# A change to a kernel

A Trainium2 kernel in raw Bass. Each change is traced through the code before it is run; then its result is given, and at the end why.

## The kernel

This version passes the check below. Parts that the changes do not touch are left out, as marked.

~~~python
from contextlib import ExitStack
import numpy as np
import concourse.bass as bass
from concourse import mybir
F32 = mybir.dt.float32
I32 = mybir.dt.int32
F32R = mybir.dt.float32r
ALU = mybir.AluOpType
ACT = mybir.ActivationFunctionType
AX = mybir.AxisListType
ds = bass.ds
P = 128
BATCH, SEQ, C = 2, 1024, 256
NT = BATCH * SEQ // P
KC = C // P
NE, FF = 4, 1024
KF = FF // P
MT = NT + NE - 1
LOADS = MT + 2
QT = 512
ROUNDS = BATCH * SEQ // QT
NBLK, BS, KS = 128, 64, 16
NROW = SEQ // BS
TAPS = KS // 2
XW = C + KS
SUPERS = 4
MACROS = 2 * SUPERS
BW = KS * BS // 2
MW = 2 * BW
TRASH = MACROS * TAPS * 2
RING = 4
TH_X, TH_W, SC_W = 0.33, 0.2, 0.6
EPS = 1e-5
UNIT = 12
EXPS = 6
STATE = 5
RP = 6
def col_of(i):
    b, half, m = i // 8, (i % 8) // 4, i % 4
    return (2 * half + b) * QT + m * P
def build(nc, x, w_rvk, w_out, decay, first, w_r, b_r, w_g, w_u, w_d, blocks, cols, rows, w_t, rram, out):
    x_v = x.rearrange("(i p) c -> p i c", p=P)
    out_v = out.rearrange("(i p) c -> p i c", p=P)
    slots_x = nc.dram_tensor("slots_x", (LOADS * P, C), F32).ap()
    slots_y = nc.dram_tensor("slots_y", (MT * P, C), F32).ap()
    with ExitStack() as ctx:
        place = {}
        def sb(name, shape, dt=F32):
            place[name] = -(-nc.sbuf_base // 32) * 32
            return ctx.enter_context(nc.sbuf_tensor(name, shape, dt))
        def over(name, base, first_col, cols_):
            return nc.alloc_sbuf_tensor_at(name, [P, cols_], F32R, offset=place[base] + 4 * first_col)[:, :]
        def bank(name):
            return ctx.enter_context(nc.psum_tensor(name, [P, 512], F32))
        def sem(name):
            return ctx.enter_context(nc.semaphore(name))
# ... lines 57 to 64 left out
        at = 0
        def part(cols_):
            nonlocal at
            at += cols_
            assert at <= NE * per_e
            return big[:, at - cols_:at]
        xc = part(NT * XW).rearrange("p (b i u) -> p b i u", b=BATCH, i=NROW // 2)
        yg_at = at
        yg = part(NT * C).rearrange("p (i c) -> p i c", i=NT)
        tr = sb("tr", [P, KC, NT * P])
        acc_cols = MACROS * MW
        acc = sb("acc", [P, acc_cols + MW])
        x_in = big[:, 0:NT * C].rearrange("p (i c) -> p i c", i=NT)
        xn = big[:, per_e:per_e + NT * C].rearrange("p (i c) -> p i c", i=NT)
        acc_runs = acc[:, :].rearrange("p (g o) -> p g o", o=BS)
        acc_slots = acc[:, 0:acc_cols].rearrange("p (g w) -> p g w", g=MACROS)
        ring = sb("ring", [P, RING, BW])
        w2 = [w.rearrange("p (h j m) -> p h j m", h=2, j=TAPS)
              for w in (kvr0[:, :, :, :, :].rearrange("p a c q t -> p (a c q t)")[:, 0:2 * MW],
                        ring[:, :, :].rearrange("p n w -> p (n w)"), acc[:, 0:2 * MW], acc[:, 2 * MW:4 * MW])]
        spare = part(MW).rearrange("p (h j o) -> p h j o", h=2, j=TAPS)
        halved = part(2 * MW).rearrange("p (h j q o) -> p h j q o", h=2, j=TAPS, q=2)
        wk = big[:, NE * per_e:]
        opq = wk[:, per_r:per_r + STATE * (QT + 1)].rearrange("p (a t) -> p a t", a=STATE)
        o0 = per_r + STATE * (QT + 1)
        b1, b2 = (wk[:, o0 + n * QT:o0 + (n + 1) * QT] for n in range(2))
        b3 = opq[:, 1, 1:QT + 1]
        x1 = wk[:, 0:NT * C].rearrange("p (i c) -> p i c", i=NT)
        x1_rows = x1.rearrange("p (b r) c -> p b r c", b=BATCH)
        o1 = NT * C
        wout_sb = wk[:, o1:o1 + KC * C].rearrange("p (k c) -> p k c", k=KC)
        wt_sb = wk[:, o1 + 512:o1 + 1024].rearrange("p (k c) -> p k c", k=KC)
        rr_sb = wk[:, o1 + 1024:o1 + 1536].rearrange("p (k c) -> p k c", k=KC)
# ... lines 98 to 115 left out
        before = th[:, 0, 0:P]
        after = h[:, 0:P]
# ... lines 118 to 135 left out
        srow_i = sb("srow_i", [P, MACROS], I32)
# ... lines 137 to 143 left out
        mv = sb("mv", [P, NT, 2])
        ve = sb("ve", [P, NT])
        eps = sb("eps", [P, 1])
# ... lines 147 to 189 left out
        py = bank("py")
# ... lines 191 to 194 left out
        eight = four + pt + [py, pr]
# ... lines 196 to 240 left out
        s_y = sem("s_y")
# ... lines 242 to 250 left out
        s_l1 = sem("s_l1")
        s_gy = [sem(f"s_gy{n}") for n in range(4)]
        s_zz = sem("s_zz")
        s_at = sem("s_at")
        s_e = sem("s_e")
        s_a1 = sem("s_a1")
        s_v1 = sem("s_v1")
        s_q0 = sem("s_q0")
        s_q2 = sem("s_q2")
        s_q1 = sem("s_q1")
        s_nm = sem("s_nm")
        s_ln = sem("s_ln")
        s_lo = sem("s_lo")
        s_xq = sem("s_xq")
        s_w1 = sem("s_w1")
        s_qt = sem("s_qt")
        s_qe = sem("s_qe")
        s_f = sem("s_f")
        s_fa = sem("s_fa")
        s_z1 = sem("s_z1")
        s_za = sem("s_za")
        s_sd2 = sem("s_sd2")
        s_sm = sem("s_sm")
        s_ws = [sem(f"s_ws{n}") for n in range(SUPERS)]
        s_sp = sem("s_sp")
        s_sv = sem("s_sv")
        s_o = sem("s_o")
        block = ctx.enter_context(nc.Block())
        N_CONST = 19
        WARM_UP = 12
        E3_TURN = 22
        MID = 8
        CHUNKS = 12
        X_TURN = 29
        EXPS_AT = 19
        SCALED_AT = EXPS_AT + 3
        SOFTMAX_AT = 6
        N_SMALL = 7
        def stepper(s):
            count = [0]
            def step(eng, ins):
                ins.then_inc(s, 1)
                count[0] += 1
                eng.wait_ge(s, count[0])
            return step
        E3_TILE = 9
        ROUND_TILES = 4
        LOOP = 2
        TAIL = LOOP + ROUND_TILES * (ROUNDS - 1)
        MAYBE = MT - 2
        def rest(eng, tile_, finish):
            used = eng.value_load(used_i[0:1, 0:1], min_val=NT, max_val=MT)
            def from_(s):
                if s == MT:
                    return finish(s - 1)
                with eng.If(used > s):
                    tile_(s)
                    from_(s + 1)
                with eng.If(used < s + 1):
                    finish(s - 1)
            from_(MAYBE)
        def skip_counts(eng, pairs_):
            for s_, now, _ in pairs_:
                eng.wait_ge(s_, now)
            for s_, _, more in pairs_:
                eng.sem_inc(s_, more)
        @block.sync
        def _(sp):
            def load_x(n):
                sp.dma_start(x_in[:, 4 * n:4 * n + 4, :], x_v[:, 4 * n:4 * n + 4, :]).then_inc(s_x[n], 16)
# ... lines 321 to 336 left out
            sp.dma_start(slots_y[MAYBE * P:MT * P, :].rearrange("(i p) c -> p i c", p=P),
                         zero.unsqueeze(1).to_broadcast([P, MT - MAYBE, C])).then_inc(s_zf, 16)
            def load_part(e, part_):
                w = big[:, e * per_e:(e + 1) * per_e]
                to = (w[:, 0:up_at], w[:, up_at:down_at], w[:, down_at:])[part_]
                from_ = (w_g, w_u, w_d)[part_][e]
                sp.dma_start(to.rearrange("p (k f) -> p k f", k=KF if part_ == 2 else KC),
                             from_.rearrange("(k p) f -> p k f", p=P)).then_inc(s_we[e], 16)
            def load_chunk(e, part_, q):
                w = big[:, e * per_e:(e + 1) * per_e]
                if part_ == 2:
                    to = w[:, down_at + q * 2 * C:down_at + (q + 1) * 2 * C].rearrange("p (k c) -> p k c", k=2)
                    from_ = w_d[e, q * 2 * P:(q + 1) * 2 * P, :].rearrange("(k p) c -> p k c", p=P)
                else:
                    k, at_ = q // 2, q % 2 * (FF // 2)
                    to = w[:, (up_at if part_ else 0) + k * FF + at_:][:, 0:FF // 2]
                    from_ = (w_u if part_ else w_g)[e, k * P:(k + 1) * P, at_:at_ + FF // 2]
                sp.dma_start(to, from_).then_inc(s_we[e], 16)
            def expert_here(e):
                sp.wait_ge(s_we[e], 16 * (CHUNKS if e else 3))
                sp.sem_inc(s_wt, 1)
            for n in range(RING):
# ... lines 359 to 365 left out
            def refill(n, slot):
                sp.wait_ge(s_ba, n - RING + 1)
                one = blocks[n:n + 1] if isinstance(n, int) else blocks[ds(n, 1)]
                sp.dma_start(ring[:, slot, :], one.rearrange("a p w -> p (a w)")).then_inc(s_bk[slot], 16)
            def refills_with(e, first_turn):
                for m in range(CHUNKS):
                    refill(RING * first_turn + m, m % RING)
                    load_chunk(e, m // 4, m % 4)
            def refills(a_, b_):
                with sp.Fori(a_, b_) as i:
                    for n in range(RING):
                        refill(RING * i + n, n)
# ... lines 378 to 393 left out
            for q in range(4):
                refill(RING * X_TURN + q, q)
                sp.dma_start(x1[:, 4 * q:4 * q + 4, :], x_v[:, 4 * q:4 * q + 4, :]).then_inc(s_l1, 16)
            for q, (to, from_) in enumerate(((wout_sb, w_out), (wt_sb, w_t), (rr_sb, rram))):
                refill(RING * X_TURN + RING + q, q)
                sp.dma_start(to, from_.rearrange("(k p) c -> p k c", p=P)).then_inc(s_l1, 16)
            refill(RING * X_TURN + RING + 3, 3)
            refills(X_TURN + 2, full)
            for n in range(full * RING, NBLK):
                refill(n, n % RING)
            sp.wait_ge(s_ba, NBLK)
            for s in range(SUPERS):
                if s == 2:
                    for n in range(2):
                        sp.wait_ge(s_ws[n], 64)
                for half in range(2):
                    for col in range(2):
                        sp.dma_start(w2[s][64 * col:64 * col + 64, half, :, :].rearrange("p j m -> p (j m)"),
                                     acc_slots[64 * half:64 * half + 64, 2 * s + col, :]).then_inc(s_ws[s], 16)
            sp.wait_ge(s_cv, 1)
            many = sp.value_load(pairs_i[0:1, 0:1], min_val=0, max_val=NBLK)
            with sp.If(many > SUPERS):
                sp.wait_ge(s_y, MT)
                with sp.Fori(0, NBLK) as n:
                    sp.wait_ge(s_sp, n + 1)
                    for col in range(2):
                        sp.dma_start(spare[64 * col:64 * col + 64, :, :, :].rearrange("p h j o -> p h (j o)"),
                                     blocks[ds(n, 1)].rearrange("a (h p) w -> (a p) h w", h=2)).then_inc(s_sd2, 16)
            for n in range(NT // 2):
                sp.wait_ge(s_fa, 2 * n + 2)
# ... lines 424 to 426 left out
        def _(g):
            step = stepper(s_k)
            step(g, g.memset(zero, 0.0))
            step(g, g.memset(eps[:, :], EPS))
            step(g, g.memset(ones[:, :], 1.0))
            step(g, g.memset(ident[:, :], 0.0))
# ... lines 433 to 459 left out
            for c in range(KC):
                whole, hi, lo = (w.rearrange("p k (d c n) -> p k d c n", d=3, c=KC)[:, :, :, c, :]
                                 for w in (wrvk_sb, w_hi, w_lo))
                g.tensor_copy(hi, whole).then_inc(s_wh, 1)
                g.wait_ge(s_wh, 2 + c)
                g.tensor_tensor(lo, whole, hi.bitcast(F32), ALU.subtract).then_inc(s_w2, 1)
            g.memset(acc[:, :], 0.0).then_inc(s_az, 1)
            g.wait_ge(s_pi, 1)
            g.wait_ge(s_xo, NT)
            g.wait_ge(s_zf, 32)
            for i in range(NT):
                g.indirect_dma_start(out=slots_x, out_offset=bass.IndirectOffsetOnAxis(ap=pos_i[:, i:i + 1], axis=0),
                                     in_=xn[:, i, :], in_offset=None).then_inc(s_sc, 16)
            g.wait_ge(s_cv, 1)
            g.wait_ge(s_az, 1)
            def add_block(n, place, turn, first_add=False):
                slot = g.value_load(slot_i[0:1, ds(n, 1)], min_val=0, max_val=TRASH)
                g.wait_ge(s_bk[place], 16 * turn)
                if not first_add:
                    g.wait_ge(s_ba, n)
                a = acc_runs[:, ds(slot, TAPS, 2), :]
                g.tensor_tensor(a, a, ring[:, place, :].rearrange("p (j o) -> p j o", j=TAPS), ALU.add)\
                    .then_inc(s_ba, 1)
            for n in range(RING):
                add_block(n, n, 1, first_add=n == 0)
            with g.Fori(1, NBLK // RING) as i:
                for n in range(RING):
                    add_block(RING * i + n, n, i + 1)
            for n in range(NBLK // RING * RING, NBLK):
                add_block(n, n % RING, n // RING + 1)
            g.wait_ge(s_y, MT)
            for n in range(2):
                g.wait_ge(s_ys[n], 16 * ((MT + 1 - n) // 2 + 1))
            for i in range(NT):
                if i == 4:
                    g.memset(xc[:, :, :, 0:KS - 1], 0.0).then_inc(s_zz, 1)
                g.indirect_dma_start(out=yg[:, i, :], out_offset=None, in_=slots_y,
                                     in_offset=bass.IndirectOffsetOnAxis(ap=pos_i[:, i:i + 1], axis=0))\
                    .then_inc(s_gy[i // 4], 16)
        @block.scalar
        def _(a):
            def high(n):
                a.wait_ge(s_tp, n + 1)
                a.activation(x_hi[:, :, col_of(2 * n):col_of(2 * n) + 2 * P].rearrange("p k (t n) -> p k t n", t=2),
                             turned[n % 3][:, :].rearrange("p (t k n) -> p k t n", t=2, k=KC), ACT.Copy)\
                    .then_inc(s_ta, 1)
            def deviation(m):
                a.wait_ge(s_ve, m + 1)
                a.activation(ve[:, 4 * m:4 * m + 4], mv[:, 4 * m:4 * m + 4, 1], ACT.Sqrt, bias=eps[:, 0:1])\
                    .then_inc(s_sd, 1)
            def normal(m):
                a.wait_ge(s_rs, m + 1)
                for i in range(4 * m, 4 * m + 4):
                    a.activation(xn[:, i, :], x_in[:, i, :], ACT.Identity, bias=nmr[:, i:i + 1],
                                 scale=rstd[:, i:i + 1]).then_inc(s_xo, 1)
            a.wait_ge(s_k, 2)
            a.activation(root0[:, :], eps[:, :], ACT.Sqrt).then_inc(s_q2, 1)
            deviation(0)
            normal(0)
            a.wait_ge(s_rw, 16)
            a.activation(wr_2[:, :, 0:NE], wr_sb[:, :, :], ACT.Copy).then_inc(s_wh, 1)
            high(0)
            deviation(1)
# ... lines 523 to 536 left out
            def piece(j, p, src):
                c, kind = p // 3, p % 3
                a.wait_ge(s_rv, RP * j + p + 1)
                dst = (kvr_loop[:, j - 1] if j else kvr0[:, 0])[:, c, kind, :]
                if kind == 2:
                    a.activation(dst, src[:, :], ACT.Tanh, scale=0.5).then_inc(s_re, 1)
                else:
                    a.activation(dst, src[:, :], ACT.Copy).then_inc(s_re, 1)
            def exps(n, c):
                a.wait_ge(s_wk, UNIT * n + 3)
                a.activation(b2, b1, ACT.Relu).then_inc(s_ex, 1)
                a.activation(b3, b1, ACT.Relu, scale=-1.0).then_inc(s_ex, 1)
                a.wait_ge(s_ex, EXPS * n + 1)
                a.activation(opq[:, 4, 1:QT + 1], b2, ACT.Exp, scale=-1.0).then_inc(s_ex, 1)
                a.wait_ge(s_ex, EXPS * n + 2)
                a.activation(fade, b3, ACT.Exp, scale=-1.0).then_inc(s_ex, 1)
                a.activation(gain, b2, ACT.Exp, scale=-1.0, bias=hs[:, 1, c:c + 1]).then_inc(s_ex, 1)
            def scaled(n, c):
                a.wait_ge(s_wk, UNIT * n + 6)
                a.activation(fade, opq[:, 3, 1:QT + 1], ACT.Copy, scale=cab[:, 1, c:c + 1]).then_inc(s_ex, 1)
            def load_slot_tile(s):
                a.dma_start(xs[:, :], slots_x[ds(s * P, P), :]).then_inc(s_xs, 16)
            def slot_tile_out(s, par):
                a.wait_ge(s_xt, s + 1)
                a.activation(xs_t[:, par, :, :], py[:, C:C + KC * P].rearrange("p (k n) -> p k n", k=KC), ACT.Copy)\
                    .then_inc(s_xe, 1)
                load_slot_tile(s + 1)
            def half_t(s, f):
                a.wait_ge(s_tr, 2 * s + f + 1)
                a.activation(h_t[:, 4 * f:4 * f + 4, :], pt[0][:, :].rearrange("p (k n) -> p k n", k=4), ACT.Copy)\
                    .then_inc(s_ht, 1)
            def tanh(s, f):
                a.wait_ge(s_gu, 2 * s + f + 1)
                a.activation(th[:, f, :], pg[f][:, :], ACT.Tanh, scale=0.5).then_inc(s_th, 1)
            def y_out(s, par, reuse):
                a.wait_ge(s_y, s + 1)
                a.wait_ge(s_ys[par], reuse + 16)
                a.activation(y_sb[:, par, :], py[:, 0:C], ACT.Copy).then_inc(s_ye, 1)
                a.wait_ge(s_ye, s + 1)
                a.dma_start(slots_y[ds(s * P, P), :], y_sb[:, par, :]).then_inc(s_ys[par], 16)
            def tile(s, par, unit=None, first_tile=False, stored=None, late=None):
                tanh(s, 0)
                if late:
                    scaled(*late)
                if not first_tile:
                    half_t(s - 1, 1)
                slot_tile_out(s + 1, 1 - par)
                tanh(s, 1)
                if unit:
                    exps(*unit)
                if not first_tile:
                    y_out(s - 1, 1 - par, stored)
                half_t(s, 0)
# ... lines 590 to 604 left out
            def all_tiles(unit):
                tile(0, 0, unit((1, 1)), first_tile=True)
                tile(1, 1, late=unit((1, 1)), stored=0)
                with a.Fori(0, ROUNDS - 1) as it:
                    for jj in range(ROUND_TILES):
                        u = (it * 2 + (2 + jj // 2), jj // 2)
                        tile(it * ROUND_TILES + (LOOP + jj), (LOOP + jj) % 2,
                             unit(u) if jj % 2 == 0 else None, late=unit(u) if jj % 2 else None,
                             stored=(it * 2 + (LOOP + jj - 1) // 2) * 16)
                for s in range(TAIL, MAYBE):
                    tile(s, s % 2, stored=(s - 1) // 2 * 16)
            a.wait_ge(s_zf, 32)
            a.wait_ge(s_pos, 1)
            e9 = a.value_load(eid_i[0:1, E3_TILE:E3_TILE + 1], min_val=0, max_val=NE - 1)
            with a.If(e9 > NE - 2):
                exps(1, 1)
                scaled(1, 1)
                with a.Fori(1, ROUNDS) as j:
                    for c in range(KC):
                        exps(j * 2 + c, c)
                        scaled(j * 2 + c, c)
                all_tiles(lambda u: None)
            with a.If(e9 < NE - 1):
                all_tiles(lambda u: u)
            def finish(s):
                half_t(s, 1)
                y_out(s, s % 2, s // 2 * 16)
                m = MT - 1 - s
                if m:
                    skip_counts(a, [(s_th, 2 * s + 2, 2 * m), (s_xe, s + 2, m), (s_ht, 2 * s + 2, 2 * m),
                                    (s_ye, s + 1, m)])
                    for q in range(s + 1, MT):
                        a.sem_inc(s_ys[q % 2], 16)
            rest(a, lambda s: tile(s, s % 2, stored=(s - 1) // 2 * 16), finish)
            a.activation(ve[:, 0:1], ve[:, 0:1], ACT.Sqrt).then_inc(s_q0, 1)
            def root(m):
                a.wait_ge(s_v1, m + 1)
                a.activation(ve[:, 4 * m:4 * m + 4], ve[:, 4 * m:4 * m + 4], ACT.Sqrt).then_inc(s_q1, 1)
            for m in range(4):
                root(m)
                a.wait_ge(s_nm, m + 1)
                for i in (4 * m + 2, 4 * m + 3):
                    a.activation(xc[:, i // 8, i % 8, KS - 1:KS - 1 + C], x1[:, i, :], ACT.Identity,
                                 bias=nmr[:, i:i + 1], scale=rstd[:, i:i + 1]).then_inc(s_lo, 1)
            for i in range(NT):
                a.wait_ge(s_qt, i + 1)
                a.activation(xqt_r[:, :, col_of(i):col_of(i) + P],
                             four[i % 2][:, 0:KC * P].rearrange("p (k n) -> p k n", k=KC), ACT.Copy).then_inc(s_qe, 1)
        @block.tensor
        def _(t):
            t.wait_ge(s_k, 7)
            def stay_warm(n):
                for _ in range(n):
                    t.matmul(pr[:, 0:P], ident[:, :], ident[:, :], start=True, stop=True)
            stay_warm(WARM_UP)
            def turn_pair(n):
                t.wait_ge(s_xo, 2 * n + 2)
                if n >= 3:
                    t.wait_ge(s_ta, n - 2)
                    t.wait_ge(s_tv, n - 2)
                for tt in range(2):
                    for k in range(KC):
                        q = (tt * KC + k) * P
                        mm = t.transpose(turned[n % 3][:, q:q + P], xn[:, 2 * n + tt, k * P:(k + 1) * P], ident[:, :])
                mm.then_inc(s_tp, 1)
            def piece(j, p, dst):
                c, kind = p // 3, p % 3
                w0 = (2 - kind) * C + c * P
                parts = [(w, src, k) for k in range(KC) for w, src in ((w_hi, x_hi), (w_lo, x_hi), (w_hi, x_lo))]
                for n, (w, src, k) in enumerate(parts):
                    mm = t.matmul(dst[:, :], w[:, k, w0:w0 + P], src[:, k, j * QT:(j + 1) * QT],
                                  start=(n == 0), stop=(n == len(parts) - 1))
                mm.then_inc(s_rv, 1)
            def logits(m, half):
                t.wait_ge(s_ta, 2 * m + half + 1)
                t.wait_ge(s_tv, 2 * m + half + 1)
                for i in range(4 * m + 2 * half, 4 * m + 2 * half + 2):
                    for q, (src, k) in enumerate((src, k) for src in (x_hi, x_lo) for k in range(KC)):
                        mm = t.matmul(py[:, 2 * NE * i:2 * NE * i + 2 * NE], src[:, k, col_of(i):col_of(i) + P],
                                      wr_2[:, k, :], start=(q == 0), stop=(q == 2 * KC - 1))
                if half:
                    mm.then_inc(s_lg, 1)
            def pieces(q0, q1):
                for q in range(q0, q1):
                    if q >= 5:
                        t.wait_ge(s_re, q - 4)
                    else:
                        t.wait_ge(s_w2, 1 + q // 3)
                        t.wait_ge(s_ta, 7 if q == 4 else 2)
                        t.wait_ge(s_tv, 7 if q == 4 else 2)
                    piece(q // RP, q % RP, ring_banks[q % 5])
            turn_pair(0)
# ... lines 697 to 735 left out
            def gate_up(s, par, f, e):
                for dst, w_at in ((pg[f], 0), (pu[f], up_at)):
                    for k in range(KC):
                        mm = t.matmul(dst[:, :], xs_t[:, par, k, :],
                                      big[:, ds(e * per_e + (w_at + k * FF + 512 * f), 512)],
                                      start=(k == 0), stop=(k == KC - 1))
                mm.then_inc(s_gu, 1)
            def turn_h(s, f, first_half=False):
                t.wait_ge(s_h, 2 * s + f + 1)
                if not first_half:
                    t.wait_ge(s_ht, 2 * s + f)
                for k in range(4):
                    q = 4 * f + k
                    mm = t.transpose(pt[0][:, k * P:(k + 1) * P], h[:, q * P:(q + 1) * P], ident[:, :])
                mm.then_inc(s_tr, 1)
            def turn_slots(s, py_free=None):
                t.wait_ge(s_xs, 16 * (s + 1))
                if py_free is not None:
                    t.wait_ge(s_ye, py_free)
                for k in range(KC):
                    mm = t.transpose(py[:, C + k * P:C + (k + 1) * P], xs[:, k * P:(k + 1) * P], ident[:, :])
                mm.then_inc(s_xt, 1)
            def down(s, after_turn=0):
                e = t.value_load(eid_i[0:1, ds(s, 1)], min_val=0, max_val=NE - 1)
                t.wait_ge(s_ht, 2 * s + 2)
                t.wait_ge(s_ye, s)
                t.wait_ge(s_xe, s + 2 + after_turn)
                for k in range(KF):
                    mm = t.matmul(py[:, 0:C], h_t[:, k, :], big[:, ds(e * per_e + (down_at + k * C), C)],
                                  start=(k == 0), stop=(k == KF - 1))
                mm.then_inc(s_y, 1)
            def tile(s, par, first_tile=False, py_free=None):
                e = t.value_load(eid_i[0:1, ds(s, 1)], min_val=0, max_val=NE - 1)
                t.wait_ge(s_wt, e + 1)
                t.wait_ge(s_xe, s + 1)
                if not first_tile:
                    t.wait_ge(s_h, 2 * s - 1)
                gate_up(s, par, 0, e)
                if not first_tile:
                    turn_h(s - 1, 1)
                turn_slots(s + 1, py_free)
                if not first_tile:
                    t.wait_ge(s_h, 2 * s)
                gate_up(s, par, 1, e)
                if first_tile:
                    t.wait_ge(s_re, RP * ROUNDS)
                else:
                    down(s - 1, after_turn=1)
                turn_h(s, 0, first_half=first_tile)
            t.wait_ge(s_pos, 1)
            t.wait_ge(s_cv, 1)
            t.wait_ge(s_re, RP * ROUNDS)
            turn_slots(0)
            tile(0, 0, first_tile=True)
            tile(1, 1)
            with t.Fori(0, ROUNDS - 1) as it:
                for jj in range(ROUND_TILES):
                    tile(it * ROUND_TILES + (LOOP + jj), (LOOP + jj) % 2, py_free=it * ROUND_TILES + (LOOP + jj - 1))
            for s in range(TAIL, MAYBE):
                tile(s, s % 2, py_free=s - 1)
            def attend(i):
                t.matmul(eight[i // 2][:, C * (i % 2):C * (i % 2) + C], ident[:, :], x1[:, i, :],
                         start=True, stop=False)
                for k in range(KC):
                    mm = t.matmul(eight[i // 2][:, C * (i % 2):C * (i % 2) + C], tr[:, k, col_of(i):col_of(i) + P], wout_sb[:, k, :],
                                  start=False, stop=(k == KC - 1))
                mm.then_inc(s_at, 1)
            def finish(s):
                t.wait_ge(s_l1, 16 * 7)
                t.wait_ge(s_wk, UNIT * 2 * ROUNDS)
                t.wait_ge(s_h, 2 * s + 1)
                attend(0)
                attend(1)
                turn_h(s, 1)
                attend(2)
                attend(3)
                down(s)
                for i in range(4, MID):
                    attend(i)
                m = MT - 1 - s
                if m:
                    skip_counts(t, [(s_xt, s + 2, m), (s_gu, 2 * s + 2, 2 * m), (s_tr, 2 * s + 2, 2 * m), (s_y, s + 1, m)])
            rest(t, lambda s: tile(s, s % 2, py_free=s - 1), finish)
            for i in range(MID, NT):
                if i == 8:
                    t.wait_ge(s_ht, 2 * MT)
                if i == 12:
                    t.wait_ge(s_ye, MT)
                    t.wait_ge(s_xe, MT + 1)
                attend(i)
            def dense(i):
                t.wait_ge(s_qe, i + 1)
                if i >= 2:
                    t.wait_ge(s_fa, i - 1)
                dst = four[2 + i % 2][:, 0:C]
                parts = [(k, w) for k in range(KC) for w in (wt_hi, wt_lo)]
                for n, (k, w) in enumerate(parts):
                    mm = t.matmul(dst, xqt_r[:, k, col_of(i):col_of(i) + P],
                                  w[:, k, :], start=(n == 0), stop=(n == 2 * KC - 1))
                mm.then_inc(s_f, 1)
            t.wait_ge(s_zz, 1)
            t.wait_ge(s_ba, NBLK)
            cols_of = [t.value_load(scol_i[0:1, s:s + 1], min_val=0, max_val=NROW // 2 - 1) for s in range(SUPERS)]
            for b in range(BATCH):
                t.wait_ge(s_ln, (b + 1) * NT // 4)
                t.wait_ge(s_lo, (b + 1) * NT // 4)
                t.wait_ge(s_a1, (b + 1) * NT // 2)
                for s in range(SUPERS):
                    t.wait_ge(s_ws[s], 64)
                    c = cols_of[s]
                    for tap in range(KS):
                        mm = t.matmul(eight[SUPERS * b + s][:, 0:C], w2[s][:, tap % 2, tap // 2, :],
                                      xc[:, b, ds(c, 1), tap:tap + C].rearrange("p a u -> p (a u)"),
                                      start=(tap == 0), stop=(tap == KS - 1))
                    mm.then_inc(s_z1, 1)
            many = t.value_load(pairs_i[0:1, 0:1], min_val=0, max_val=NBLK)
            with t.If(many > SUPERS):
                t.wait_ge(s_za, 2 * SUPERS)
                t.sem_inc(s_sp, 1)
                with t.Fori(0, NBLK) as n:
                    c = t.value_load(cp_i[0:1, ds(n, 1)], min_val=0, max_val=NROW // 2 - 1)
                    t.wait_ge(s_sm, n * 2 + 2)
                    t.wait_ge(s_sv, n + 1)
                    for tap in range(KS):
                        mm = t.matmul(pt[0][:, :].rearrange("p (b u) -> p b u", b=BATCH),
                                      halved[:, tap % 2, tap // 2, :, :].rearrange("p q o -> p (q o)"),
                                      xc[:, :, ds(c, 1), tap:tap + C].rearrange("p b a u -> p b (a u)"),
                                      start=(tap == 0), stop=(tap == KS - 1))
                    mm.then_inc(s_sp, 1)
            t.wait_ge(s_w1, 1)
            t.wait_ge(s_za, SUPERS)
            for i in range(NT):
                t.wait_ge(s_xq, i // 8 + 1)
                if i >= 2:
                    t.wait_ge(s_qe, i - 1)
                for k in range(KC):
                    mm = t.transpose(four[i % 2][:, k * P:(k + 1) * P], xq[:, i, k * P:(k + 1) * P], ident[:, :])
                mm.then_inc(s_qt, 1)
                if i:
                    dense(i - 1)
            dense(NT - 1)
        @block.vector
        def _(v):
            step = stepper(s_p)
            def moments(m):
                own = range(4 * m, 4 * m + 4)
                v.wait_ge(s_x[m], 16)
                for i in own:
                    ins = v.bn_stats(stats[:, i, :], x_in[:, i, :])
                step(v, ins)
                for i in own:
                    ins = v.bn_aggr(mv[:, i, :], stats[:, i, :])
                ins.then_inc(s_ve, 1)
            def scales(m):
                own = slice(4 * m, 4 * m + 4)
                v.wait_ge(s_sd, m + 1)
                step(v, v.reciprocal(rstd[:, own], ve[:, own]))
                v.scalar_tensor_tensor(out=nmr[:, own], in0=mv[:, own, 0], scalar=-1.0, in1=rstd[:, own],
                                       op0=ALU.mult, op1=ALU.mult).then_inc(s_rs, 1)
            def low(n):
                v.wait_ge(s_ta, n + 1)
                own = slice(col_of(2 * n), col_of(2 * n) + 2 * P)
                v.tensor_tensor(x_lo[:, :, own].rearrange("p k (t n) -> p k t n", t=2),
                                turned[n % 3][:, :].rearrange("p (t k n) -> p k t n", t=2, k=KC),
                                x_hi[:, :, own].bitcast(F32).rearrange("p k (t n) -> p k t n", t=2),
                                ALU.subtract).then_inc(s_tv, 1)
            moments(0)
            scales(0)
# ... lines 904 to 925 left out
            v.scalar_tensor_tensor(out=oh.rearrange(flat), in0=hits, scalar=1.0, in1=oh.rearrange(flat),
                                   op0=ALU.is_equal, op1=ALU.mult).then_inc(s_oh, 1)
            v.tensor_tensor(lg, lg, mx.unsqueeze(2).to_broadcast([P, NT, NE]), ALU.subtract).then_inc(s_sub, 1)
            v.wait_ge(s_cn, 1)
            step(v, v.tensor_tensor_scan(incl.rearrange("p e i -> p (e i)"), new_expert, py[:, 192:256], 0.0,
# ... lines 931 to 965 left out
            step(v, v.tensor_scalar(firstc, seenc, 0.0, None, ALU.is_equal))
            v.tensor_scalar(first_b, ones[:, :], firstc, None, ALU.mult).then_inc(s_fb, 1)
            step(v, v.tensor_tensor(tmp, same, iota_r, ALU.mult))
            step(v, v.tensor_reduce(fidx, tmp, AX.X, ALU.max))
# ... lines 970 to 995 left out
            step(v, v.tensor_tensor(hs[:, 0, :], wv[:, :], uv[:, :], ALU.add))
            v.tensor_scalar(hs[:, 1, :], hs[:, 0, :], 0.0, None, ALU.min).then_inc(s_hs, 1)
            v.wait_ge(s_hs, 1)
            v.tensor_scalar(hs[:, 0, :], hs[:, 0, :], -1.0, 0.0, ALU.mult, ALU.min).then_inc(s_hs, 1)
# ... lines 1000 to 1041 left out
            def act_half(s, f):
                v.wait_ge(s_th, 2 * s + f + 1)
                v.scalar_tensor_tensor(out=th[:, f, :], in0=th[:, f, :], scalar=1.0, in1=pu[f][:, :],
                                       op0=ALU.add, op1=ALU.mult).then_inc(s_ha, 1)
                v.wait_ge(s_ha, 2 * s + f + 1)
                v.scalar_tensor_tensor(out=h[:, 512 * f:512 * f + 512], in0=pg[f][:, :], scalar=0.5,
                                       in1=th[:, f, :], op0=ALU.mult, op1=ALU.mult).then_inc(s_h, 1)
            def tile(s, unit=None, part_a=None, part_b=None, j_static=False):
                act_half(s, 0)
                if unit:
                    wkv(*unit, part_a, j_static)
                act_half(s, 1)
                if unit:
                    wkv(*unit, part_b, j_static)
            PARTS = [((0, 3), (3, 6)), ((6, 9), (9, UNIT))]
            wkv(0, 0, 0, (0, UNIT), j_static=True)
            def all_tiles(unit):
                for s in range(LOOP):
                    tile(s, unit((1, 0, 1)), *PARTS[s], j_static=True)
                with v.Fori(0, ROUNDS - 1) as it:
                    for jj in range(ROUND_TILES):
                        tile(it * ROUND_TILES + (LOOP + jj), unit((it * 2 + (2 + jj // 2), it + 1, jj // 2)), *PARTS[jj % 2])
                for s in range(TAIL, MAYBE):
                    tile(s)
            e9 = v.value_load(eid_i[0:1, E3_TILE:E3_TILE + 1], min_val=0, max_val=NE - 1)
            with v.If(e9 > NE - 2):
                wkv(1, 0, 1, (0, UNIT), j_static=True)
                with v.Fori(1, ROUNDS) as j:
                    for c in range(KC):
                        wkv(j * 2 + c, j, c, (0, UNIT))
                all_tiles(lambda u: None)
            with v.If(e9 < NE - 1):
                all_tiles(lambda u: u)
            def finish(s):
                m = MT - 1 - s
                if m:
                    skip_counts(v, [(s_ha, 2 * s + 2, 2 * m), (s_h, 2 * s + 2, 2 * m)])
            rest(v, tile, finish)
            step = stepper(s_e)
            v.wait_ge(s_l1, 16 * 7)
            pos_w, neg_w = th[:, 0, :].rearrange("p (k c) -> p k c", k=KC), th[:, 1, :].rearrange("p (k c) -> p k c", k=KC)
            step(v, v.tensor_scalar(pos_w, wt_sb, TH_W, SC_W, ALU.is_gt, ALU.mult))
            step(v, v.tensor_scalar(neg_w, wt_sb, -TH_W, -SC_W, ALU.is_lt, ALU.mult))
            step(v, v.tensor_tensor(pos_w, pos_w, neg_w, ALU.add))
            step(v, v.tensor_tensor(pos_w, pos_w, rr_sb, ALU.add))
            step(v, v.tensor_scalar(wt_hi, pos_w, -0.5, None, ALU.mult))
            v.scalar_tensor_tensor(out=wt_lo, in0=pos_w, scalar=-0.5, in1=wt_hi.bitcast(F32), op0=ALU.mult,
                                   op1=ALU.subtract).then_inc(s_w1, 1)
            v.wait_ge(s_q0, 1)
            def sums_of(m):
                v.wait_ge(s_gy[m], 64)
                v.wait_ge(s_at, 4 * m + 4)
                own = range(4 * m, 4 * m + 4)
                for i in own:
                    v.scalar_tensor_tensor(out=x1[:, i, :], in0=yg[:, i, :], scalar=top_w[:, i:i + 1],
                                           in1=eight[i // 2][:, C * (i % 2):C * (i % 2) + C],
                                           op0=ALU.mult, op1=ALU.add).then_inc(s_a1, 1)
                v.wait_ge(s_a1, 4 * m + 4)
                for i in own:
                    ins = v.bn_stats(stats[:, i, :], x1[:, i, :])
                step(v, ins)
                for i in own:
                    ins = v.bn_aggr(mv[:, i, :], stats[:, i, :])
                step(v, ins)
                v.tensor_scalar(ve[:, 4 * m:4 * m + 4], mv[:, 4 * m:4 * m + 4, 1], EPS, None, ALU.add).then_inc(s_v1, 1)
            def normalise(m):
                v.wait_ge(s_q1, m + 1)
                own = slice(4 * m, 4 * m + 4)
                step(v, v.reciprocal(rstd[:, own], ve[:, own]))
                v.scalar_tensor_tensor(out=nmr[:, own], in0=mv[:, own, 0], scalar=-1.0, in1=rstd[:, own],
                                       op0=ALU.mult, op1=ALU.mult).then_inc(s_nm, 1)
                for i in (4 * m, 4 * m + 1):
                    v.tensor_scalar(xc[:, i // 8, i % 8, KS - 1:KS - 1 + C], x1[:, i, :], mv[:, i, 0:1],
                                    rstd[:, i:i + 1], ALU.subtract, ALU.mult).then_inc(s_ln, 1)
            for m in range(4):
                sums_of(m)
                normalise(m)
            v.wait_ge(s_ln, NT // 2)
            def quantise(b):
                v.wait_ge(s_lo, 4 * b + 4)
                src = xc[:, b, :, KS - 1:KS - 1 + C]
                dst = xq[:, 8 * b:8 * b + 8, :]
                step(v, v.tensor_scalar(dst, src, TH_X, None, ALU.is_gt))
                v.scalar_tensor_tensor(out=dst, in0=src, scalar=-TH_X, in1=dst, op0=ALU.is_lt,
                                       op1=ALU.subtract).then_inc(s_xq, 1)
            quantise(0)
            def conv_sums(b):
                for s in range(SUPERS):
                    r = v.value_load(srow_i[0:1, s:s + 1], min_val=0, max_val=NROW // 2 - 1)
                    v.wait_ge(s_z1, b * SUPERS + s + 1)
                    if b or s:
                        v.wait_ge(s_za, b * SUPERS + s)
                    rows_ = x1_rows[:, b, ds(r, 1), :].rearrange("p a c -> p (a c)")
                    v.tensor_tensor(rows_, rows_, eight[SUPERS * b + s][:, 0:C], ALU.add).then_inc(s_za, 1)
            conv_sums(0)
            quantise(1)
            conv_sums(1)
            v.wait_ge(s_za, 2 * SUPERS)
            many = v.value_load(pairs_i[0:1, 0:1], min_val=0, max_val=NBLK)
            with v.If(many > SUPERS):
                v.sem_inc(s_sv, 1)
                with v.Fori(0, NBLK) as n:
                    v.wait_ge(s_sd2, n * 32 + 32)
                    for q in range(2):
                        v.tensor_scalar(halved[:, :, :, q, :], spare[:, :, :, :], own_half[:, ds(n, 1)], None, ALU.mult)\
                            .then_inc(s_sm, 1)
                    r = v.value_load(rows_i[0:1, ds(n, 1)], min_val=0, max_val=NROW // 2 - 1)
                    v.wait_ge(s_sp, n + 2)
                    v.wait_ge(s_sv, n + 1)
                    rows_ = x1_rows[:, :, ds(r, 1), :].rearrange("p b a c -> p b (a c)")
                    v.scalar_tensor_tensor(out=rows_, in0=pt[0][:, :].rearrange("p (b u) -> p b u", b=BATCH),
                                           scalar=spill[:, ds(n, 1)], in1=rows_, op0=ALU.mult, op1=ALU.add)\
                        .then_inc(s_sv, 1)
                v.wait_ge(s_sv, NBLK + 1)
# ... lines 1156 to 1158 left out
def kernel(**inputs):
# ... lines 1160 to 1162 left out
    def chunks(v):
        return v.reshape(KC, P).T
# ... lines 1165 to 1184 left out
    args = {k: nc.dram_tensor(k, v.shape, mybir.dt.from_np(v.dtype), kind="ExternalInput").ap()
            for k, v in arrays.items()}
    out = nc.dram_tensor("out", (BATCH * SEQ, C), F32, kind="ExternalOutput").ap()
# ... lines 1188 to 1191 left out
~~~

## The check

Each version is built for the chip and then run in the instruction-level simulator with its race detector on. The run must end, and the outputs must be finite and agree with the reference within bounds. A version can fail by a data race, a semaphore race, a deadlock, NaN or inf, wrong values, a read of memory that it has not written, or a refusal by the build. The simulator fills memory that was never written with NaN and refuses most reads of bytes that still belong to an earlier tile. The race detector takes semaphore waits and drains, with what follows from them, as order. Queue order serves between TensorE's matmuls and transposes, except in the row-tile case below; on another engine it does not order a compute instruction's write after an earlier compute instruction's read, whatever the distance. It also counts as data races, when nothing orders them, two engines on one PSUM bank and 32-partition quadrant, reads included; two matmuls from different row tiles of one tiling mode into one bank and quadrant; and two Pool instructions in which different Q7 cores both read or both write the same 16 partitions, the cores being counted from each operand's start partition. A wait on an engine's compute instruction covers its earlier compute instructions. Most reads of SBUF or PSUM bytes last written under another tensor's name are refused, padding included.

## Change 1, to the kernel above

~~~diff
--- before.py
+++ after.py
@@ -23,6 +23,8 @@
 NROW = SEQ // BS
 TAPS = KS // 2
 XW = C + KS
+HW = XW // 2
+HC = C // 2
 SUPERS = 4
 MACROS = 2 * SUPERS
 BW = KS * BS // 2
@@ -82,6 +84,8 @@
         w2 = [w.rearrange("p (h j m) -> p h j m", h=2, j=TAPS)
               for w in (kvr0[:, :, :, :, :].rearrange("p a c q t -> p (a c q t)")[:, 0:2 * MW],
                         ring[:, :, :].rearrange("p n w -> p (n w)"), acc[:, 0:2 * MW], acc[:, 2 * MW:4 * MW])]
+        xd = part(BATCH * (NROW // 2) * 3 * HW).rearrange("p (b i q k) -> p b i q k", b=BATCH, i=NROW // 2, q=3)
+        w_sum = part((SUPERS - 1) * MW).rearrange("p (s j m) -> p s j m", s=SUPERS - 1, j=TAPS)
         spare = part(MW).rearrange("p (h j o) -> p h j o", h=2, j=TAPS)
         halved = part(2 * MW).rearrange("p (h j q o) -> p h j q o", h=2, j=TAPS, q=2)
         wk = big[:, NE * per_e:]
@@ -270,6 +274,9 @@
         s_z1 = sem("s_z1")
         s_za = sem("s_za")
         s_sd2 = sem("s_sd2")
+        s_wsum = sem("s_wsum")
+        s_xd = sem("s_xd")
+        s_xo2 = sem("s_xo2")
         s_sm = sem("s_sm")
         s_ws = [sem(f"s_ws{n}") for n in range(SUPERS)]
         s_sp = sem("s_sp")
@@ -406,6 +413,7 @@
                 if s == 2:
                     for n in range(2):
                         sp.wait_ge(s_ws[n], 64)
+                    sp.wait_ge(s_gy[3], 64)
                 for half in range(2):
                     for col in range(2):
                         sp.dma_start(w2[s][64 * col:64 * col + 64, half, :, :].rearrange("p j m -> p (j m)"),
@@ -488,11 +496,10 @@
             for n in range(NBLK // RING * RING, NBLK):
                 add_block(n, n % RING, n // RING + 1)
             g.wait_ge(s_y, MT)
+            g.memset(xc[:, :, :, 0:KS - 1], 0.0).then_inc(s_zz, 1)
             for n in range(2):
                 g.wait_ge(s_ys[n], 16 * ((MT + 1 - n) // 2 + 1))
             for i in range(NT):
-                if i == 4:
-                    g.memset(xc[:, :, :, 0:KS - 1], 0.0).then_inc(s_zz, 1)
                 g.indirect_dma_start(out=yg[:, i, :], out_offset=None, in_=slots_y,
                                      in_offset=bass.IndirectOffsetOnAxis(ap=pos_i[:, i:i + 1], axis=0))\
                     .then_inc(s_gy[i // 4], 16)
@@ -639,13 +646,19 @@
             a.activation(ve[:, 0:1], ve[:, 0:1], ACT.Sqrt).then_inc(s_q0, 1)
             def root(m):
                 a.wait_ge(s_v1, m + 1)
-                a.activation(ve[:, 4 * m:4 * m + 4], ve[:, 4 * m:4 * m + 4], ACT.Sqrt).then_inc(s_q1, 1)
+                a.activation(ve[:, 4 * m:4 * m + 4], mv[:, 4 * m:4 * m + 4, 1], ACT.Sqrt, bias=eps[:, 0:1])\
+                    .then_inc(s_q1, 1)
             for m in range(4):
                 root(m)
                 a.wait_ge(s_nm, m + 1)
                 for i in (4 * m + 2, 4 * m + 3):
                     a.activation(xc[:, i // 8, i % 8, KS - 1:KS - 1 + C], x1[:, i, :], ACT.Identity,
                                  bias=nmr[:, i:i + 1], scale=rstd[:, i:i + 1]).then_inc(s_lo, 1)
+            a.wait_ge(s_zz, 1)
+            for b in range(BATCH):
+                a.wait_ge(s_ln, (b + 1) * NT // 4)
+                a.wait_ge(s_lo, (b + 1) * NT // 4)
+                a.activation(xd[:, b, :, 2, 0:HW - 1], xc[:, b, :, 1:XW - 1:2], ACT.Copy).then_inc(s_xo2, 1)
             for i in range(NT):
                 a.wait_ge(s_qt, i + 1)
                 a.activation(xqt_r[:, :, col_of(i):col_of(i) + P],
@@ -793,28 +806,33 @@
                     tile(it * ROUND_TILES + (LOOP + jj), (LOOP + jj) % 2, py_free=it * ROUND_TILES + (LOOP + jj - 1))
             for s in range(TAIL, MAYBE):
                 tile(s, s % 2, py_free=s - 1)
-            def attend(i):
+            def attend_x(i):
                 t.matmul(eight[i // 2][:, C * (i % 2):C * (i % 2) + C], ident[:, :], x1[:, i, :],
                          start=True, stop=False)
+            def attend_t(i):
                 for k in range(KC):
                     mm = t.matmul(eight[i // 2][:, C * (i % 2):C * (i % 2) + C], tr[:, k, col_of(i):col_of(i) + P], wout_sb[:, k, :],
                                   start=False, stop=(k == KC - 1))
                 mm.then_inc(s_at, 1)
+            def attend(i):
+                attend_x(i)
+                attend_t(i)
             def finish(s):
                 t.wait_ge(s_l1, 16 * 7)
                 t.wait_ge(s_wk, UNIT * 2 * ROUNDS)
                 t.wait_ge(s_h, 2 * s + 1)
                 attend(0)
-                attend(1)
                 turn_h(s, 1)
-                attend(2)
-                attend(3)
+                attend_x(1)
+                attend_x(2)
                 down(s)
-                for i in range(4, MID):
-                    attend(i)
+                attend_t(1)
+                attend_t(2)
                 m = MT - 1 - s
                 if m:
                     skip_counts(t, [(s_xt, s + 2, m), (s_gu, 2 * s + 2, 2 * m), (s_tr, 2 * s + 2, 2 * m), (s_y, s + 1, m)])
+                for i in range(3, MID):
+                    attend(i)
             rest(t, lambda s: tile(s, s % 2, py_free=s - 1), finish)
             for i in range(MID, NT):
                 if i == 8:
@@ -836,18 +854,32 @@
             t.wait_ge(s_zz, 1)
             t.wait_ge(s_ba, NBLK)
             cols_of = [t.value_load(scol_i[0:1, s:s + 1], min_val=0, max_val=NROW // 2 - 1) for s in range(SUPERS)]
+            def whole(b, s=0):
+                for tap in range(KS):
+                    mm = t.matmul(eight[0 if b == 0 else 7][:, 0:C], w2[s][:, tap % 2, tap // 2, :],
+                                  xc[:, b, ds(cols_of[s], 1), tap:tap + C].rearrange("p a u -> p (a u)"),
+                                  start=(tap == 0), stop=(tap == KS - 1))
+                mm.then_inc(s_z1, 1)
+            def half_length(out_, w, s, plane):
+                for j in range(TAPS):
+                    mm = t.matmul(out_, w[:, j, :],
+                                  xd[:, :, ds(cols_of[s], 1), plane, j:j + HC].rearrange("p b a u -> p b (a u)"),
+                                  start=(j == 0), stop=(j == TAPS - 1))
+                mm.then_inc(s_z1, 1)
+            t.wait_ge(s_ws[0], 64)
             for b in range(BATCH):
                 t.wait_ge(s_ln, (b + 1) * NT // 4)
                 t.wait_ge(s_lo, (b + 1) * NT // 4)
                 t.wait_ge(s_a1, (b + 1) * NT // 2)
-                for s in range(SUPERS):
-                    t.wait_ge(s_ws[s], 64)
-                    c = cols_of[s]
-                    for tap in range(KS):
-                        mm = t.matmul(eight[SUPERS * b + s][:, 0:C], w2[s][:, tap % 2, tap // 2, :],
-                                      xc[:, b, ds(c, 1), tap:tap + C].rearrange("p a u -> p (a u)"),
-                                      start=(tap == 0), stop=(tap == KS - 1))
-                    mm.then_inc(s_z1, 1)
+                whole(b)
+            t.wait_ge(s_xo2, BATCH)
+            for s in range(1, SUPERS):
+                t.wait_ge(s_wsum, s)
+                half_length(eight[2 * s][:, 0:C].rearrange("p (b u) -> p b u", b=BATCH), w_sum[:, s - 1], s, 2)
+                t.wait_ge(s_xd, 2 * BATCH)
+                for q in range(2):
+                    half_length(eight[2 * s - 1][:, C * q:C * q + C].rearrange("p (b u) -> p b u", b=BATCH),
+                                w2[s][:, q, :, :], s, q)
             many = t.value_load(pairs_i[0:1, 0:1], min_val=0, max_val=NBLK)
             with t.If(many > SUPERS):
                 t.wait_ge(s_za, 2 * SUPERS)
@@ -863,7 +895,7 @@
                                       start=(tap == 0), stop=(tap == KS - 1))
                     mm.then_inc(s_sp, 1)
             t.wait_ge(s_w1, 1)
-            t.wait_ge(s_za, SUPERS)
+            t.wait_ge(s_za, 2 + 2 * (SUPERS - 2))
             for i in range(NT):
                 t.wait_ge(s_xq, i // 8 + 1)
                 if i >= 2:
@@ -1088,6 +1120,11 @@
             v.scalar_tensor_tensor(out=wt_lo, in0=pos_w, scalar=-0.5, in1=wt_hi.bitcast(F32), op0=ALU.mult,
                                    op1=ALU.subtract).then_inc(s_w1, 1)
             v.wait_ge(s_q0, 1)
+            def weight_sum(s):
+                v.wait_ge(s_ws[s], 64)
+                v.tensor_tensor(w_sum[:, s - 1], w2[s][:, 0, :, :], w2[s][:, 1, :, :], ALU.add).then_inc(s_wsum, 1)
+            v.wait_ge(s_y, MT)
+            weight_sum(1)
             def sums_of(m):
                 v.wait_ge(s_gy[m], 64)
                 v.wait_ge(s_at, 4 * m + 4)
@@ -1102,8 +1139,8 @@
                 step(v, ins)
                 for i in own:
                     ins = v.bn_aggr(mv[:, i, :], stats[:, i, :])
-                step(v, ins)
-                v.tensor_scalar(ve[:, 4 * m:4 * m + 4], mv[:, 4 * m:4 * m + 4, 1], EPS, None, ALU.add).then_inc(s_v1, 1)
+                ins.then_inc(s_v1, 1)
+                v.wait_ge(s_v1, m + 1)
             def normalise(m):
                 v.wait_ge(s_q1, m + 1)
                 own = slice(4 * m, 4 * m + 4)
@@ -1117,6 +1154,14 @@
                 sums_of(m)
                 normalise(m)
             v.wait_ge(s_ln, NT // 2)
+            v.wait_ge(s_zz, 1)
+            for b in range(BATCH):
+                v.wait_ge(s_lo, 4 * b + 4)
+                evens, odds, nexts = (xc[:, b, :, n:n + XW - 2:2] for n in range(3))
+                for q, own in enumerate((evens, nexts)):
+                    v.tensor_tensor(xd[:, b, :, q, 0:HW - 1], own, odds, ALU.subtract).then_inc(s_xd, 1)
+            for s in range(2, SUPERS):
+                weight_sum(s)
             def quantise(b):
                 v.wait_ge(s_lo, 4 * b + 4)
                 src = xc[:, b, :, KS - 1:KS - 1 + C]
@@ -1125,17 +1170,33 @@
                 v.scalar_tensor_tensor(out=dst, in0=src, scalar=-TH_X, in1=dst, op0=ALU.is_lt,
                                        op1=ALU.subtract).then_inc(s_xq, 1)
             quantise(0)
-            def conv_sums(b):
-                for s in range(SUPERS):
-                    r = v.value_load(srow_i[0:1, s:s + 1], min_val=0, max_val=NROW // 2 - 1)
-                    v.wait_ge(s_z1, b * SUPERS + s + 1)
-                    if b or s:
-                        v.wait_ge(s_za, b * SUPERS + s)
-                    rows_ = x1_rows[:, b, ds(r, 1), :].rearrange("p a c -> p (a c)")
-                    v.tensor_tensor(rows_, rows_, eight[SUPERS * b + s][:, 0:C], ALU.add).then_inc(s_za, 1)
-            conv_sums(0)
+            conv_at = [v.value_load(srow_i[0:1, s:s + 1], min_val=0, max_val=NROW // 2 - 1) for s in range(SUPERS)]
+            def whole_sum(b):
+                v.wait_ge(s_z1, b + 1)
+                if b:
+                    v.wait_ge(s_za, b)
+                rows_ = x1_rows[:, b, ds(conv_at[0], 1), :].rearrange("p a c -> p (a c)")
+                v.tensor_tensor(rows_, rows_, eight[0 if b == 0 else 7][:, 0:C], ALU.add).then_inc(s_za, 1)
+            def half_sums(s):
+                rows_ = x1_rows[:, :, ds(conv_at[s], 1), :].rearrange("p b a (m q) -> p q b (a m)", q=2)
+                n = 2 + 3 * (s - 1)
+                both = eight[2 * s][:, 0:C].rearrange("p (b m) -> p b m", b=BATCH)
+                v.wait_ge(s_z1, n + 1)
+                v.wait_ge(s_za, 2 * s)
+                for q in range(2):
+                    ins = v.tensor_tensor(rows_[:, q], rows_[:, q], both, ALU.add)
+                ins.then_inc(s_za, 1)
+                v.wait_ge(s_z1, n + 3)
+                v.wait_ge(s_za, 2 * s + 1)
+                for q in range(2):
+                    ins = v.tensor_tensor(rows_[:, q], rows_[:, q],
+                                          eight[2 * s - 1][:, C * q:C * q + C].rearrange("p (b m) -> p b m", b=BATCH), ALU.add)
+                ins.then_inc(s_za, 1)
+            whole_sum(0)
             quantise(1)
-            conv_sums(1)
+            whole_sum(1)
+            for s in range(1, SUPERS):
+                half_sums(s)
             v.wait_ge(s_za, 2 * SUPERS)
             many = v.value_load(pairs_i[0:1, 0:1], min_val=0, max_val=NBLK)
             with v.If(many > SUPERS):
~~~

### Trace

1. The hunks in order.
   - `HW = 136`, `HC = 128`.
   - `xd` and `w_sum` are carved from `big`; `spare` and `halved` shift up.
   - New semaphores: `s_wsum`, `s_xd`, `s_xo2`.
   - SP waits `s_gy[3]` 64 at s == 2.
   - The Pool memset of `xc` columns 0..14 moves before the gathers.
   - `root` reads `mv` with bias `eps`; ACT writes `xd` plane 2.
   - `attend` is split and reordered in `finish`.
   - PE convolution: `whole` into banks 0 and 7, `half_length` into banks 2s and 2s-1. The later `s_za` wait becomes 6.
   - DVE: `weight_sum`, a changed `s_v1`, two `xd` planes, `whole_sum`, `half_sums`.

2. Space and overlap in `big`. `load_part` gives 2048 + 2048 + 2048 = 6144 columns per expert, so the limit is 24576. `xc` takes 0..4352, `yg` ..8448, `xd` (2·8·3·136 = 6528) ..14976, `w_sum` (3072) ..18048, `spare` ..19072, `halved` ..21120. The assert holds, and `x1` at 24576 and above is untouched. All of these carry the one name `big`.

3. Are expert weights still being read when the new parts are written? `weight_sum(1)` follows `v.wait_ge(s_y, MT)`, which is reached only after the last `down`, real or counted by `skip_counts` behind `wait_ge(s_y, s + 1)`. The DVE writes of `xd` come later on the same queue. ACT's plane 2 follows `s_v1`, which DVE raises after that wait. The Pool memset follows `g.wait_ge(s_y, MT)`. The weight loads precede the tiles through `s_wt`. Each write is ordered.

4. SP's new wait: can it close a cycle? `s_gy[3]` needs the Pool gathers, which need `s_y` and `s_ys` from PE and ACT. None of those waits for `s_ws[2]` or `s_ws[3]`. DVE asks for `s_ws[1]` before `sums_of`, and that is issued before SP's wait. `weight_sum(2)` and `(3)` come after the sums. SP itself needs no later DVE result before those DMAs. No cycle; 4 gathers × 16 = 64.

5. `root`. `s_v1` now rides on the last `bn_aggr` of the group, m + 1 per group, and covers the earlier ones. ACT reads `mv` column 1 plus `eps`, set before `a.wait_ge(s_k, 2)`. The write of `ve[:, 0:4]` follows the `s_q0` instruction through DVE's `wait_ge(s_q0, 1)` and then `s_v1`. DVE's own read of `mv` follows `v.wait_ge(s_v1, m + 1)`. The value sqrt(var + eps) is unchanged.

6. `finish` on PE. `attend(0)` closes in bank 0 columns 0..255. After `turn_h`, `attend_x(1)` starts in bank 0 columns 256..511. Its start clears the bank's bits, but attend 0 needs no more accumulation. `attend_x(2)` starts in bank 1, and `down` uses `py`, bank 6. Then `attend_t(1)` and `attend_t(2)` add where bits are set: the Trainium skill's PSUM page has bits changed only by TensorE, cleared per bank and quadrant, and nothing cleared banks 0 or 1 in between. `attend(3)` starts in bank 1 after 2 is finished. `s_at` counts 1, 2, 3 in index order. Banks 1..3 are written after `turn_h` waited `s_h` 2s + 2, as formerly. ACT's read of `py` in `y_out` meets only banks 1..3 until the i == 8 and i == 12 waits.

7. Do attends left running after `s_y` reaches MT lose inputs? They read `x1`, `tr` and `wout_sb`, not the reused expert area. DVE rewrites `x1` only after `s_at`.

8. The split convolution. Evens are 0,2..268, odds 1,3..269, nexts 2,4..270: 135 each, matching `0:HW - 1`. `xc` is written on 0..14 and 15..270, so column 271 is never read. `half_length` reads j..j+127, at most 134, so `xd` column 135 is unread. With weights w0 and w1: S = (w0+w1)·O; even output = w0·E + w1·O = S + w0·(E-O); odd output = w0·O + w1·N = S + w1·(N-O). Planes 0 and 1 with `w2[s][:, q]` agree, and plane 2 is O. Shapes: stationary 128×128, moving [128, 2, 128], output 256 columns. All operands are fp32 in SBUF.

9. Convolution inputs. PE waits `s_xo2` 2 (two ACT instructions), `s_wsum` s (1, 2, 3) and `s_xd` 4 (two batches × two planes). Direct reads of `w2[s]` follow `s_wsum`, raised after `v.wait_ge(s_ws[s], 64)`. For `w2[0]`, `t.wait_ge(s_ws[0], 64)` stands first. Zeros: ACT, DVE and PE each wait `s_zz`. The rows of `xc` are covered by `s_ln` 4/8 and `s_lo` 4/8 on ACT and PE, and by `s_ln` 8 with `s_lo` on DVE.

10. Banks against DVE reads. `whole(0)` writes bank 0 after `s_a1` 8, when banks 0..3 have been read; DVE may be in 4..7. `whole(1)` writes bank 7 after `s_a1` 16. Then s = 1 writes 2 and 1, s = 2 writes 4 and 3, s = 3 writes 6 and 5; all eight are distinct. The two q groups share bank 2s-1 but run one after the other, and the second start clears bits of a finished group. DVE reads this bank only after both.

11. Counts. `s_z1`: whole 1, 2; s = 1 gives 3, 4, 5; s = 2 gives 6, 7, 8; s = 3 gives 9, 10, 11. DVE waits n + 1 = 3, 6, 9 and n + 3 = 5, 8, 11. `s_za`: 1, 2, then 3/4, 5/6, 7/8, with waits 2, 3, 4, 5, 6, 7. The total 8 meets `2 * SUPERS`. PE's wait for 6 covers banks 0, 7, 2, 1, 4 and 3. Transposes and `dense` use `four`, the first four of `eight`, so banks 5 and 6 stay DVE's.

12. Is the in-place add in `half_sums` raced? q = 0 and q = 1 touch even and odd columns of `x1` and only the second increments; a wait on it covers the first. The view `p b a (m q) -> p q b (a m)` merges a (step 256, count 1) with m (step 2, count 128), which is consistent. Earlier ACT reads of `x1` are covered by DVE's `s_lo` 8, and DVE's own reads by `s_ln` 8 and the steps.

13. Conditional branch: `halved` and `spare` lie clear of `xd`, and SP writes them after `s_y`. `pt[0]`, bank 4, is reused after `s_za` 8. Left out are the `xq` layout and lines 1156 to 1158; nothing printed there changes.

14. Weighing. No fault was met. The riskiest new access is PE's overwriting of bank 3 in `dense` after the half sums, closed by `t.wait_ge(s_za, 2 + 2 * (SUPERS - 2))`. Residual doubt lies in how the builder takes the stepped slices. The forecast is a pass.

Verdict before the run: it passes the check (chance of passing: 84 in 100).

### Result

The version passed the check. It also gave the right result on a Trainium2 chip.

## Why change 1 passed

A near version failed with a data race:

~~~text
PsumBankConflict: PSUM bank conflict (core 0): DVE READ(pg0) and the earlier PE WRITE(pg0) both use PSUM bank 0, partitions 0-31, and nothing orders them: the earlier instruction is PE instruction #817 and engine DVE is only synchronized with PE instructions through #801.
Prior Instruction I-4438 :  PE Matmult out=[dt.float32@pg0_set+256:[[512, 128], [1, 256]]] in=[dt.float32@big_set:R[PE_tmp_4436][[31237, 128], [1, 256]], dt.float32@kvr0_set+1920:[[3072, 128], [1, 128]]] start_tensor_calc=False stop_tensor_calc=True tile_size=(128, 128) tile_position=(0, 0)  update:S[s_z1]++1
[cut]
~~~

From that version to this one:

~~~diff
--- before.py
+++ after.py
@@ -855,7 +855,7 @@
             t.wait_ge(s_ba, NBLK)
             cols_of = [t.value_load(scol_i[0:1, s:s + 1], min_val=0, max_val=NROW // 2 - 1) for s in range(SUPERS)]
-            def whole(b, s):
+            def whole(b, s=0):
                 for tap in range(KS):
-                    mm = t.matmul(eight[s][:, C * b:C * b + C], w2[s][:, tap % 2, tap // 2, :],
+                    mm = t.matmul(eight[0 if b == 0 else 7][:, 0:C], w2[s][:, tap % 2, tap // 2, :],
                                   xc[:, b, ds(cols_of[s], 1), tap:tap + C].rearrange("p a u -> p (a u)"),
                                   start=(tap == 0), stop=(tap == KS - 1))
@@ -872,5 +872,5 @@
                 t.wait_ge(s_lo, (b + 1) * NT // 4)
                 t.wait_ge(s_a1, (b + 1) * NT // 2)
-                whole(b, 0)
+                whole(b)
             t.wait_ge(s_xo2, BATCH)
             for s in range(1, SUPERS):
@@ -1177,5 +1177,5 @@
                     v.wait_ge(s_za, b)
                 rows_ = x1_rows[:, b, ds(conv_at[0], 1), :].rearrange("p a c -> p (a c)")
-                v.tensor_tensor(rows_, rows_, eight[0][:, C * b:C * b + C], ALU.add).then_inc(s_za, 1)
+                v.tensor_tensor(rows_, rows_, eight[0 if b == 0 else 7][:, 0:C], ALU.add).then_inc(s_za, 1)
             def half_sums(s):
                 rows_ = x1_rows[:, :, ds(conv_at[s], 1), :].rearrange("p b a (m q) -> p q b (a m)", q=2)
~~~

The easiest place to break is PE's second whole convolution, which runs beside DVE's first read. DVE enters `whole_sum(0)` on `v.wait_ge(s_z1, b + 1)`, so `s_z1` at 1. PE then issues `whole(1)` after `t.wait_ge(s_a1, (b + 1) * NT // 2)`, at 16, and nothing there waits for `s_za`.

In the near version `whole(1)` wrote `eight[s][:, C * b:C * b + C]`, that is bank 0 from column 256. The message shows this write: `pg0_set+256`, stationary `kvr0_set+1920` (`w2[0]`, tap 15), `update:S[s_z1]++1`. It names the DVE read of pg0 as unordered with it. The DVE instruction is not printed, but DVE is synchronized through #801, sixteen matmuls before #817, which is the end of `whole(0)`; the read of pg0 behind `s_z1` at 1 is `whole_sum(0)`. Disjoint columns do not help. The PSUM skill page and the message both count a conflict per bank and 32-partition quadrant.

Here both sides use `eight[0 if b == 0 else 7][:, 0:C]`, so the read is in bank 0 and the write in bank 7. The `s_a1` wait at 16 ends the earlier reads of bank 7. The half-length groups keep the same separation: DVE reads `eight[2 * s]` while PE fills `eight[2 * s - 1]`, and it reads the latter only at `s_z1` n + 3, after both column groups.

The trace in hindsight. The forecast was right. Step 10 decided it: `whole(0)` in bank 0, `whole(1)` in bank 7, "all eight are distinct". Step 11's counts, 11 for `s_z1` and 8 for `s_za`, recount correctly.

Step 6 is false in "meets only banks 1..3": `attend_t(1)` is issued after `down` and writes bank 0, columns 256 to 511, so bank 0 is among the banks met too. `py` is still in none of them. Step 13 is also wrong in "SP writes them": SP writes only `spare`, and DVE writes `halved` with `v.tensor_scalar`, after its own wait for `s_y`, so the conclusion holds.

The bank numbers of `pt[0]` and `py`, and the expert size in step 2, rest on left-out definitions, inferred from `eight = four + pt + [py, pr]` and the load shapes. The pass settles step 14's doubt about the stepped slices, and the separate chip run gave the right result.

To carry over. When a convolution's outputs are regrouped in PSUM, check for each semaphore value that releases a DVE read which bank PE may write next; another column range of the same bank is no separation.
